# A change to a kernel

A Trainium2 kernel in raw Bass. Each change is traced through the code before it is run; then its result is given, and at the end why.

## The inputs

From the reference program:

~~~python
kernel_name = 'mk_adaln_ffn_d2_seqx_r4_f4bc80'
~~~

The reference program's inputs, by name, type and shape:

~~~text
x: float32 [32, 256, 256]
cond_8: float32 [32, 8]
L0_cond_W_up: float32 [8, 512, 256]
L0_cond_b_up: float32 [8, 512]
L0_cond_W_gate: float32 [8, 512, 256]
L0_cond_b_gate: float32 [8, 512]
L0_cond_W_down: float32 [8, 256, 512]
L0_cond_b_down: float32 [8, 256]
L0_ffn_attn_norm_w: float32 [256]
L0_ffn_ffn_norm_w: float32 [256]
L0_ffn_wq: float32 [256, 256]
L0_ffn_wk: float32 [64, 256]
L0_ffn_wv: float32 [64, 256]
L0_ffn_wo: float32 [256, 256]
L0_ffn_gate_w: float32 [8, 256]
L0_ffn_expert_w: float32 [8, 256, 256]
L1_cond_W_base: float32 [256, 256]
L1_cond_b_base: float32 [256]
L1_cond_As: float32 [8, 16, 256]
L1_cond_Bs: float32 [8, 256, 16]
L1_ffn_gate_w: float32 [16, 256]
L1_ffn_Wg: float32 [16, 512, 256]
L1_ffn_Wu: float32 [16, 512, 256]
L1_ffn_Wd: float32 [16, 256, 512]
L1_ffn_Ws_g: float32 [512, 256]
L1_ffn_Ws_u: float32 [512, 256]
L1_ffn_Ws_d: float32 [256, 512]
~~~

## The kernel

This version passes the check below. Parts that the changes do not touch are left out, as marked.

~~~python
from contextlib import ExitStack
import concourse.bass as bass
from concourse import mybir
F32 = mybir.dt.float32
F32R = mybir.dt.float32r
BF16 = mybir.dt.bfloat16
SP, PE = mybir.EngineType.SP, mybir.EngineType.PE
U32 = mybir.dt.uint32
ALU = mybir.AluOpType
ACT = mybir.ActivationFunctionType
AX_X = mybir.AxisListType.X
P = 128
B, S, D = 32, 256, 256
TT = S // P
# ... lines 15 to 18 left out
def until(engine, semaphore, value):
    if not (isinstance(value, int) and value <= 0):
        engine.wait_ge(semaphore, value)
# ... lines 22 to 25 left out
def rolled(engine, first, body, last, written_out=1):
# ... lines 27 to 43 left out
NH, NKV, HD = 16, 4, 16
G = NH // NKV
VW = NKV * HD
HALF = 2 * HD
QB = G // 2
# ... lines 49 to 53 left out
        def sb(name, shape, dt=F32):
            return ctx.enter_context(nc.sbuf_tensor(name, shape, dt))
# ... lines 56 to 58 left out
        self.k_rows = sb("k_rows", [P, 4])
# ... lines 60 to 84 left out
def cond_ffn_phase(nc, sem, x_t, w_ug, w_dn, cond, c0, at, front, norm_w, w_qk, k_rows, w_v, w_o, ident_in, mask_in, place_in, route_consts):
    UG = 2 * KT * H0
    DN = HT0 * D
    with ExitStack() as ctx:
        def sb(name, shape, dt=F32):
            return ctx.enter_context(nc.sbuf_tensor(name, shape, dt))
# ... lines 91 to 103 left out
        dn_hi = [sb(f"dn_hi{p}", [P, DN], F32R) for p in range(2)]
        dn_lo = [sb(f"dn_lo{p}", [P, DN], F32R) for p in range(2)]
# ... lines 106 to 146 left out
        def _(sp):
# ... lines 148 to 196 left out
            for b in range(Front.BATCHES):
                sp.wait_ge(c0_out[b], 16)
                front.load(sp, b)
# ... lines 200 to 208 stand in the diff
        def _(act):
            def x_high(j, par):
# ... lines 211 to 222 left out
            def silu(j, par, q):
# ... lines 224 to 227 left out
                for m in range(2):
                    t = 2 * q + m
                    nc.scalar.activation(act_up[q][:, m, :], ps_up[q][:, m, :], ACT.Silu,
                                         bias=ug_bias[par][:, t:t + 1]).then_inc(silu_done, 1)
# ... lines 232 to 311 left out
        def _(dve):
# ... lines 313 to 354 left out
            def finish(j, par):
# ... lines 356 to 359 left out
                bias = dn_bias[par][:].unsqueeze(1).broadcast_to([P, TT, D])
# ... lines 361 to 391 left out
            def body(j, par, has_prev, has_next):
# ... lines 393 to 407 left out
                elif is_at(j, par, 28):
                    front.mean_squares(dve, 1)
                elif is_at(j, par, 29):
# ... lines 411 to 418 stand in the diff
        @block.tensor
        def _(pe):
# ... lines 421 to 443 left out
            def down(j, par):
# ... lines 445 to 451 left out
                for t in range(TT):
                    for h in range(HT0):
                        toks = slice(t * P, (t + 1) * P)
# ... lines 455 to 491 left out
class Front:
    BATCHES = 2
    def __init__(self, nc, ctx, bank_ctx, sem, at, c0):
        def sb(name, shape, dt=F32):
            return ctx.enter_context(nc.sbuf_tensor(name, shape, dt))
        self.nc, self.at, self.c0 = nc, at, c0
# ... lines 498 to 503 left out
        self.normed = sb("normed", [P, TT, D])
# ... lines 505 to 511 stand in the diff
        self.set_done = sem("front_set_done")
# ... lines 513 to 518 left out
        self.normed_done = sem("normed_done")
# ... lines 520 to 523 left out
        self.k_hi_done = sem("k_hi_done")
# ... lines 525 to 531 stand in the diff
        self.nc.gpsimd.memset(self.minus_half[:], -0.5).then_inc(self.set_done, 1)
        self.nc.gpsimd.memset(self.v[:], 0.0).then_inc(self.set_done, 1)
        pool.wait_ge(self.set_done, 2)
        self.nc.gpsimd.memset(self.v[:, :, :, HD:HD + 1], 1.0).then_inc(self.set_done, 1)
    def load(self, sp, b):
        until(sp, self.normed_done, 2 * b - 2)
        sp.dma_start(self.c0n[b % 2][:], self.c0[b:b + 1].rearrange("b p t d -> (b p) t d")).then_inc(self.c0n_in[b % 2], 16)
    def square_sums(self, act, b):
        act.wait_ge(self.c0n_in[b % 2], 16 * (b // 2) + 16)
        until(act, self.msq_done, b)
        for t in range(TT):
            until(act, self.ssq_done, 2 * b + t)
            self.nc.scalar.activation(self.squares[:], self.c0n[b % 2][:, t, :], ACT.Square, accum_out=self.ssq[:, t:t + 1]).then_inc(self.ssq_done, 1)
    def mean_squares(self, dve, b):
        dve.wait_ge(self.ssq_done, 2 * b + 2)
        until(dve, self.rstd_done, b)
        self.nc.vector.tensor_scalar(self.msq[:], self.ssq[:], 1.0 / D, EPS, ALU.mult, ALU.add).then_inc(self.msq_done, 1)
    def roots(self, pool, b):
        pool.wait_ge(self.msq_done, b + 1)
        until(pool, self.normed_done, 2 * b)
        self.nc.gpsimd.tensor_tensor(self.rstd[:], self.msq[:], self.minus_half[:, 0:TT], ALU.pow).then_inc(self.rstd_done, 1)
    def normalise(self, act, b):
        act.wait_ge(self.rstd_done, b + 1)
        for t in range(TT):
            self.nc.scalar.activation(self.normed[:, t, :], self.c0n[b % 2][:, t, :], ACT.Copy, scale=self.rstd[:, t:t + 1]).then_inc(self.normed_done, 1)
# ... lines 557 to 563 left out
    def norm_high(self, act, b):
        act.wait_ge(self.norm_t_done, b + 1)
        self.nc.scalar.activation(self.nt_hi[:].rearrange("p k s -> p (k s)"), self.piece_b[:], ACT.Copy).then_inc(self.nt_hi_done, 1)
    def norm_low(self, dve, b):
        dve.wait_ge(self.nt_hi_done, b + 1)
        self.nc.vector.tensor_tensor(self.nt_lo[:].rearrange("p k s -> p (k s)"), self.piece_b[:],
                                     self.nt_hi[:].rearrange("p k s -> p (k s)").bitcast(F32), ALU.subtract).then_inc(self.b_free, 1)
    def keys_values(self, pe):
        at, nt_hi, nt_lo = self.at, self.nt_hi, self.nt_lo
# ... lines 573 to 575 left out
        for t in range(TT):
            toks = slice(t * P, (t + 1) * P)
            out = self.piece_b[:, S + t * 2 * VW:S + (t + 1) * 2 * VW]
            beside(self.nc, out, VW, (nt_hi, nt_lo), toks, at.wv, True)
            last = beside_last(self.nc, out, VW, (nt_hi, nt_lo), toks, at.wv)
        last.then_inc(self.kv_done, 1)
# ... lines 582 to 589 stand in the diff
        dve.wait_ge(self.kv_done, b + 1)
        dve.wait_ge(self.k_hi_done, 2 * b + 2)
# ... lines 592 to 601 stand in the diff
            last = exact_product(self.nc, self.piece_a[:, c * S:(c + 1) * S], (at.wqk_hi[:, k, c, :], at.wqk_lo[:, k, c, :]),
                                 (self.nt_hi[:, k, :], self.nt_lo[:, k, :]), k == 0, k == KT - 1)
        if c == QB - 1:
            last.then_inc(self.queries_done, 1)
# ... lines 606 to 623 stand in the diff
    nc.tensor.matmul(out[:, 0:width], lo[:, 0, toks], weights[:, 0, 0:width], start=False, stop=False)
def beside_last(nc, out, width, rows, toks, weights):
# ... lines 626 to 628 left out
def attention_phase(nc, sem, c0, at, front, x, sums, sorted_rows, results, routes, shared, we_source, later_weights, shared_sources, ended):
    with ExitStack() as ctx:
        def sb(name, shape, dt=F32):
            return ctx.enter_context(nc.sbuf_tensor(name, shape, dt))
# ... lines 633 to 636 left out
        piece_a, piece_b, a_free, b_free, normed_done = front.piece_a, front.piece_b, front.a_free, front.b_free, front.normed_done
        c0r = [sb(f"c0r{p}", [P, TT, D]) for p in range(2)]
        x_sb = [sb(f"x_sb{n}", [P, TT, D]) for n in range(4)]
        squares2 = sb("squares2", [P, D])
# ... lines 641 to 649 stand in the diff
        weights_diag1 = [sb(f"weights_diag1_{p}", [P, NKV, G * P]) for p in range(2)]
        weights_diag0 = sb("weights_diag0", [P, NKV, G * P])
# ... lines 652 to 675 left out
        nothing = sb("nothing", [P, 2 * TT, 2])
# ... lines 677 to 695 left out
        rows_word = sb("rows_word", [1, TILES0 // 2])
# ... lines 697 to 702 stand in the diff
        t_hi, t_lo = ([first[:].rearrange("p k (c s) -> p c k s", c=2), rest[:].rearrange("p k c s -> p (k c s)")[:, 0:2 * KT * P].rearrange("p (c k s) -> p c k s", c=2, k=KT),
                       more[:]] for first, rest, more in ((nt_hi, at.wqk_hi, t_more_hi), (nt_lo, at.wqk_lo, t_more_lo)))
# ... lines 705 to 708 left out
        set_done = sem("at_set_done")
# ... lines 710 to 726 left out
        max_hi_done = sem("max_hi_done")
        max_parts_done = [sem(f"max_parts_done{q}") for q in range(2)]
        shift_in = [sem(f"shift_in{q}") for q in range(2)]
        turned_done = [sem(f"at_turned_done{g}") for g in range(NKV)]
# ... lines 731 to 752 left out
        product_done = sem("so_product_done")
# ... lines 754 to 762 stand in the diff
        def later(i, n):
            return i[0], i[1] + n
        def exists(b):
            return not isinstance(b[0], int) or 0 <= 4 * b[0] + b[1] < B
        def times(a, b, c):
            return (4 * a) * b[0] + (a * b[1] + c)
# ... lines 769 to 772 left out
        def pieces_ahead(order, name, i):
            names = [n for n, _, _ in order]
            at_i = 4 * i[0] + i[1]
            whole = sum(0 <= n + off < end for n in range(FIRST, at_i) for _, off, end in order)
            return whole + sum(0 <= at_i + off < end for _, off, end in order[:names.index(name)])
        def per_a(name, i):
            return pieces_ahead(A_ORDER, name, i)
        def per_b(name, i):
            return pieces_ahead(B_ORDER, name, i)
        def slot(round_, g):
            return ring[(4 * round_ + g) % SLOTS]
# ... lines 784 to 792 left out
        def even(i):
# ... lines 794 to 805 left out
        def _(sp):
            def load_to_add(b):
                if exists(later(b, -2)):
                    sp.wait_ge(a_free, per_a("out_proj", b) + 1)
                    alone(sp)
                sp.dma_start(c0r[b[1] % 2][:], c0[bass.ds(times(1, b, 0), 1)].rearrange("b p t d -> (b p) t d")).then_inc(c0r_in[b[1] % 2], 16)
# ... lines 812 to 814 left out
                sp.dma_start(x_sb[n][:], x[bass.ds(times(1, b, 0), 1)].rearrange("b p t d -> (b p) t d")).then_inc(x_in[n], 16)
# ... lines 816 to 826 stand in the diff
                sp.dma_start(sums[bass.ds(times(1, b, 0), 1)].rearrange("b p t d -> (b p) t d"), x_sb[b[1] % 4][:]).then_inc(sum_out[b[1] % 4], 16)
# ... lines 828 to 838 left out
            def load_rows(s):
                if s == 0:
                    sp.wait_ge(turned_done[NKV - 1], 3 * (B - 1))
# ... lines 842 to 849 stand in the diff
                    sp.wait_ge(cleared, 16 * EM)
# ... lines 851 to 858 left out
            def body(i):
# ... lines 860 to 866 left out
                if exists(later(i, -1)):
# ... lines 868 to 879 stand in the diff
                    load_later(i[1] - 12)
            over_batches(body)
            load_to_add((0, B - 1))
            for s in range(STEPS):
# ... lines 884 to 886 left out
                elif s == 4:
                    sp.wait_ge(values_done[1], NKV * (B - 1))
# ... lines 889 to 905 left out
        def _(pool):
# ... lines 907 to 924 left out
            def add_x(b):
                pool.wait_ge(a_free, per_a("out_proj", later(b, 2)) + 1)
                pool.wait_ge(x_in[b[1] % 4], 16 * turn4(b) + 16)
                nc.gpsimd.tensor_tensor(x_sb[b[1] % 4][:], x_sb[b[1] % 4][:], h_sb[b[1] % 4][:], ALU.add).then_inc(sum_done, 1)
            def body(i):
                if exists(i):
# ... lines 931 to 938 stand in the diff
                    keep_earlier(i, 0)
                if exists(later(i, -5)):
                    scatter(later(i, -5), 1)
# ... lines 942 to 953 stand in the diff
                pool.dma_start(results[2 * P * s:2 * P * (s + 1), :].rearrange("(c p) d -> p c d", p=P), done_sb[s % 4]).then_inc(stored[s % 4], 16)
# ... lines 955 to 992 left out
        def _(act):
# ... lines 994 to 1000 left out
            def exps(b, r, h):
                tile = (weights_diag1[b[1] % 2], weights_diag0, weights_full)[r]
                act.wait_ge(turned_done[2 * h], times(3, b, r + 1))
                act.wait_ge(turned_done[2 * h + 1], times(3, b, r + 1))
                nc.scalar.activation(tile[:, 2 * h:2 * h + 2, :], slot_pair(2 * r, h)[:], ACT.Exp).then_inc(exp_done, 2)
# ... lines 1006 to 1008 left out
            def empty_values(i, q):
                act.wait_ge(values_done[q], times(NKV, later(i, -q), NKV))
                nc.scalar.activation(ot_sb[q][:].rearrange("p j s -> p (j s)"), piece_a[:], ACT.Copy).then_inc(a_free, 1)
            def h_high(i):
                act.wait_ge(h_t_done, times(1, i, -1))
                nc.scalar.activation(ht_hi[:].rearrange("p k s -> p (k s)"), piece_b[:], ACT.Copy).then_inc(ht_hi_done, 1)
            def out_high(i):
                act.wait_ge(out_t_done, times(1, i, 0))
                nc.scalar.activation(o_hi[:].rearrange("p k s -> p (k s)"), piece_b[:], ACT.Copy).then_inc(o_hi_done, 1)
            def keep_shift(i):
# ... lines 1019 to 1034 stand in the diff
                    exps(i, 1, 0)
                if has_h:
# ... lines 1037 to 1059 stand in the diff
                    act.wait_ge(routes.we_in, 16 * WE_PARTS)
                    nc.scalar.activation(part_of(routes.we_hi, part), part_of(routes.we, part), ACT.Copy,
                                         scale=at.norm2[:, part // 4:part // 4 + 1]).then_inc(we_hi_done, 1)
            over_batches(body)
            def high(s):
# ... lines 1065 to 1095 left out
        def _(dve):
            def maxima(b, r, h):
                dve.wait_ge(scores_done, times(12, b, 4 * r + 2 * h + 2))
                banks, groups = slot_pair(2 * r + 1, h)[:], slice(2 * h, 2 * h + 2)
                if r < 2:
                    out, src = neg_max[1][:, groups, 2 * r:2 * r + 2], banks.rearrange("p g (j s) -> p g j s", j=2)
                else:
                    out, src = neg_max[0][:, groups, :], banks.rearrange("p g (j s) -> p g j s", j=G)
                nc.vector.tensor_reduce(out, src, AX_X, ALU.max, negate=True).then_inc(max_done, 2)
# ... lines 1105 to 1111 stand in the diff
                dve.wait_ge(max_t_done, times(2, i, 2))
                nc.vector.tensor_copy(shift[0][:], piece_b[0:2 * NH, 0:P]).then_inc(b_free, 1)
            def by_head():
                return piece_a[:].rearrange("p (j g c) -> p j g c", j=G, g=NKV)
            def inverse_sums(i, q):
                dve.wait_ge(heads_done, times(2, i, q - 1))
                nc.vector.reciprocal(rinv[q][:].unsqueeze(3), by_head()[:, :, :, HD:HD + 1]).then_inc(rinv_done, 1)
# ... lines 1119 to 1164 left out
            def odds_and_one(b):
                dve.wait_ge(odds_done, pair_times(1, b, 1))
                nc.vector.tensor_tensor(odds1[:], odds[:], ones[:], ALU.add).then_inc(pick_step, 1)
# ... lines 1168 to 1326 left out
            def move_rows(n):
                if n < 2 * EM - 1:
# ... lines 1329 to 1335 left out
                    nc.vector.tensor_scalar(beyond, routes.row[:], bound[:, e:e + 1], gain[:, e:e + 1], ALU.is_ge, ALU.mult).then_inc(moved_step, 1)
                    dve.wait_ge(moved_step, 2 * n + 1)
                    nc.vector.tensor_tensor(moved[(n + 1) % 2], moved[n % 2] if n else routes.row[:], beyond, ALU.add).then_inc(moved_step, 1)
                elif n == 2 * EM - 1:
# ... lines 1340 to 1347 stand in the diff
                    for t in range(2 * TT):
# ... lines 1349 to 1384 stand in the diff
                if has_before:
                    divide(i, 0)
                if has_h:
                    h_low(i)
                if has_scores:
                    maxima(s, 1, 0)
                if has_before:
# ... lines 1392 to 1408 stand in the diff
                    keep_logits(i)
# ... lines 1410 to 1428 stand in the diff
                for part in weight_parts(i):
                    dve.wait_ge(we_hi_done, part + 1)
                    nc.vector.scalar_tensor_tensor(out=part_of(routes.we_lo, part), in0=part_of(routes.we, part), scalar=at.norm2[:, part // 4:part // 4 + 1],
                                                   in1=part_of(routes.we_hi, part).bitcast(F32), op0=ALU.mult, op1=ALU.subtract).then_inc(we_lo_done, 1)
            nc.vector.memset(ones[:], 1.0).then_inc(ones_done, 1)
# ... lines 1434 to 1440 stand in the diff
                until(dve, product_done, s - 2)
                nc.vector.tensor_tensor(t_lo[s % 3], turned[s % 3], t_hi[s % 3].bitcast(F32), ALU.subtract).then_inc(so_lo_done, 1)
# ... lines 1443 to 1517 left out
        def _(pe):
# ... lines 1519 to 1521 left out
            def scores(i, r):
# ... lines 1523 to 1535 stand in the diff
                    for rest in range(2):
                        for g in range(NKV):
                            rows = slice(32 * g, 32 * g + (HALF if rest else HD))
# ... lines 1539 to 1545 stand in the diff
                        rows = slice(32 * g, 32 * g + 32)
                        out = slot(2 * r + 1, g).rearrange("p (c s) -> p c s", s=keys)[:, :, q * P + 32 * n:(q + 1) * P]
                        last = nc.tensor.matmul(out, at.placeb[rows, n, :], at.maskb[rows, 0:len(heads_), 0:left_], start=False, stop=(n == NKV - 1))
                        if n == NKV - 1:
                            last.then_inc(scores_done, 1)
            def turned_scores(i, r):
                if r == 0:
                    ring_free(times(12, i, 10), times(12, i, 0))
                    pe.wait_ge(shift_in[1], times(32, i, 32))
                elif r == 1:
                    ring_free(times(12, i, 14), times(12, i, 4))
# ... lines 1557 to 1573 stand in the diff
                until(pe, a_free, per_a(name, i))
            def take_b(name, i):
                until(pe, b_free, per_b(name, i))
            def values(i, q):
                b = later(i, -1) if q else i
                take_a(f"values_q{q}", i)
                if q:
                    pe.wait_ge(exp_done, times(12, b, 12))
                    pe.wait_ge(kept_done, times(8, b, 4))
                    parts = ((weights_diag1[b[1] % 2], 1), (weights_full, 0))
                else:
                    pe.wait_ge(kept_done, times(8, b, 8))
# ... lines 1586 to 1592 stand in the diff
            def turn_max(i, q):
                b = later(i, q)
                take_b(f"shift_q{q}", i)
                pe.wait_ge(max_parts_done[q], times(1, b, 1))
                nc.tensor.transpose(piece_b[0:2 * NH, 0:P], max_parts[q][:].rearrange("p h n -> p (h n)").bitcast(F32), at.ident[:]).then_inc(max_t_done, 1)
# ... lines 1598 to 1602 left out
            def turn_rows(src):
                for t in range(TT):
                    for k in range(KT):
                        last = nc.tensor.transpose(piece_b[:, k * S + t * P:k * S + (t + 1) * P], src[:, t, k * P:(k + 1) * P], at.ident[:])
# ... lines 1607 to 1613 stand in the diff
                take_b("h_t", i)
                pe.wait_ge(a_free, per_a("out_proj", i) + 1)
                turn_rows(h_sb[b[1] % 4]).then_inc(h_t_done, 1)
            def turn_out(i):
                take_b("out_t", i)
                pe.wait_ge(a_free, per_a("heads_q1", i) + 1)
# ... lines 1620 to 1627 left out
            def project_out(i):
                take_a("out_proj", i)
                pe.wait_ge(b_free, per_b("out_t", later(i, -1)) + 1)
                for t in range(TT):
                    toks = slice(t * P, (t + 1) * P)
# ... lines 1633 to 1648 left out
            def gate(i, first):
                if first:
                    take_b("route", i)
                pe.wait_ge(b_free, per_b("h_t", i) + 1)
                for t in range(TT):
                    toks = slice(t * P, (t + 1) * P)
                    c = t * 2 * EM
                    beside(nc, piece_b[:, c:c + 2 * EM], EM, (ht_hi, ht_lo), toks, at.gate, True)
# ... lines 1657 to 1670 stand in the diff
                    turn_norm(i)
                if has_before:
# ... lines 1673 to 1679 left out
                if has_scores:
                    scores(i, 1)
                if has_before:
# ... lines 1683 to 1699 stand in the diff
                    values(i, 0)
# ... lines 1701 to 1767 left out
        def sb(name, shape, dt=F32):
            return ctx.enter_context(nc.sbuf_tensor(name, shape, dt))
# ... lines 1770 to 1779 left out
class SharedWeights:
    PARTS = 8
    def __init__(self, nc, ctx, sem):
        def sb(name, shape, dt=F32):
            return ctx.enter_context(nc.sbuf_tensor(name, shape, dt))
# ... lines 1785 to 1787 left out
        self.gu_lo = sb("sh_gu_lo", [P, 2 * KT * H1], F32R)
        self.dn_lo = sb("sh_dn_lo", [P, HT1 * D], F32R)
# ... lines 1790 to 1794 left out
        self.gu_hi = sb("sh_gu_hi", [P, 2 * KT * H1], F32R)
        self.dn_hi = sb("sh_dn_hi", [P, HT1 * D], F32R)
# ... lines 1797 to 1807 left out
    def high(self, act, n):
# ... lines 1809 to 1831 left out
        def sb(name, shape, dt=F32):
            return ctx.enter_context(nc.sbuf_tensor(name, shape, dt))
# ... lines 1834 to 1842 left out
        self.scores = sb("scores", [P, TT, 2 * P])
        self.work = sb("work", [P, GROUPS, S])
        self.vals = sb("vals", [P, GROUPS, CAP])
        self.at = sb("at", [P, GROUPS, CAP], U32)
        self.rows = sb("rows", [P, GROUPS, CAP])
        self.rows_t = sb("rows_t", [P, GROUPS, CAP])
        self.row0_in = sem("tk_row0_in")
        self.soft_step, self.expd_done, self.turned_done, self.work_set = each("soft_step"), each("expd_done"), each("turned_done"), each("work_set")
# ... lines 1851 to 1858 left out
        first, last = self.SETS[s]
# ... lines 1860 to 1886 left out
        first, last = self.SETS[s]
# ... lines 1888 to 1915 left out
        first, last = self.SETS[s]
# ... lines 1917 to 1929 left out
class FirstExpert:
# ... lines 1931 to 1935 left out
        self.toks = routes.we[:, 1, HT1 * D:2 * HT1 * D].rearrange("p (c d) -> p c d", d=D)
        self.gu_hi = routes.we_hi[:, 0, :]
        self.gu_lo = routes.we_hi[:, 1, :]
# ... lines 1939 to 1947 left out
    def high(self, act, n):
# ... lines 1949 to 1963 left out
    def gather(self, pool, c, toks, hs_rows, parts=range(4)):
# ... lines 1965 to 1972 left out
        def sb(name, shape, dt=F32):
            return ctx.enter_context(nc.sbuf_tensor(name, shape, dt))
# ... lines 1975 to 1979 left out
        gu_hi, gu_lo, dn_hi, dn_lo = shared.gu_hi, shared.gu_lo, shared.dn_hi, shared.dn_lo
# ... lines 1981 to 2469 left out
def experts_phase(nc, sem, hs_rows, slot_row, slot_weight, w_gu, w_dn, first_expert, eo, ident, out_rows, out_out):
    GU = 2 * KT * H1
    DN = HT1 * D
    CT = TILES // 2
    CN = CT * P
    with ExitStack() as ctx:
        def sb(name, shape, dt=F32):
            return ctx.enter_context(nc.sbuf_tensor(name, shape, dt))
# ... lines 2478 to 2480 left out
        gu_hi = [first_expert.gu_hi, sb("gu_hi1", [P, GU], F32R)]
        gu_lo = [first_expert.gu_lo, sb("gu_lo1", [P, GU], F32R)]
        dn_hi = [sb(f"ex_dn_hi{p}", [P, DN], F32R) for p in range(2)]
        dn_lo = [sb(f"ex_dn_lo{p}", [P, DN], F32R) for p in range(2)]
# ... lines 2485 to 2487 left out
        toks = [first_expert.toks, sb("toks1", [P, CT, D])]
# ... lines 2489 to 2533 left out
            def load(e):
                until(sp, gu_hi_done, e)
                until(sp, gu_lo_done, e)
                sp.dma_start(gu_raw[:], w_gu[bass.ds(e, 1)].rearrange("e p n -> (e p) n")).then_inc(gu_in, 16)
                until(sp, dn_hi_done, e)
                until(sp, dn_lo_done, e)
                sp.dma_start(dn_raw[:], w_dn[bass.ds(e, 1)].rearrange("e p n -> (e p) n")).then_inc(dn_in, 16)
# ... lines 2541 to 2764 left out
        def sem(name):
            return ctx.enter_context(nc.semaphore(name))
# ... lines 2767 to 2774 left out
        rows = "b s d -> (b s) d"
        moe_w_in, expert_gu_in, expert_d_in = (sem(n) for n in ("moe_w_in", "expert_gu_in", "expert_d_in"))
        at = AttentionConstants(nc, ctx, sem)
# ... lines 2778 to 2785 left out
        front = Front(nc, ctx, front_banks, passing_later_sem, at, c0)
# ... lines 2787 to 2819 left out
    later = np.arange(P)[None, :] > np.arange(P)[:, None]
    q_rows = a[F0 + "wq"].reshape(NKV, QB, HALF, D).swapaxes(0, 1)
    k_rows = np.zeros((1, NKV, HALF, D), np.float32)
# ... lines 2823 to 2875 left out
~~~

## The check

Each version is built for the chip and then run in the instruction-level simulator with its race detector on. The run must end, and the outputs must be finite and agree with the reference within bounds. A version can fail by a data race, a semaphore race, a deadlock, NaN or inf, wrong values, a read of memory that it has not written, or a refusal by the build. The simulator fills memory that was never written with NaN and refuses most reads of bytes that still belong to an earlier tile.

## Change 1, to the kernel above

~~~diff
--- before.py
+++ after.py
@@ -200,9 +200,7 @@
             for j in range(PAIRS - WRITTEN_OUT, PAIRS):
                 load_pair(j)
             load_down(PAIRS - 1, 1)
-            sp.wait_ge(front.q_lo_done, 1)
-            sp.wait_ge(front.a_free, 1)
-            front.move_heads(sp, front.q_t[:])
+            front.move_high(sp, 0, front.q_t[:])
             sp.wait_ge(c0_done, B)
             sp.dma_start(c0[B - 1:B].rearrange("b p t d -> (b p) t d"), c0_sb[1][:]).then_inc(c0_last, 16)
         @block.scalar
@@ -411,8 +409,7 @@
                     front.norm_low(dve, 0)
                 elif is_at(j, par, 30):
                     front.keep_kv(dve, 0, front.k_t, front.v)
-                    for c in range(QB):
-                        front.low_q(dve, 0, front.q_t, c)
+                    front.low_q(dve, 0, front.q_t)
             def last():
                 finish(PAIRS - 1, 1)
             rolled(dve, first, body, last, WRITTEN_OUT)
@@ -505,7 +502,7 @@
         self.nt_hi = sb("nt_hi", [P, KT, S], F32R)
         self.nt_lo = sb("nt_lo", [P, KT, S], F32R)
         self.q_t = sb("q_t0", [P, 2, G, S], F32R)
-        self.k_t = sb("k_t0", [P, 3, S], F32R)
+        self.k_t = [sb(f"k_t0_{m}", [P, S], F32R)[:] for m in range(3)]
         self.v = sb("v0", [P, TT, NKV, 32])
         self.piece_a = bank_ctx.enter_context(nc.psum_tensor("piece_a", [P, 512], F32))
         self.piece_b = bank_ctx.enter_context(nc.psum_tensor("piece_b", [P, 512], F32))
@@ -525,7 +522,7 @@
         self.k_odd_done = sem("k_odd_done")
         self.q_hi_done = sem("q_hi_done")
         self.q_lo_done = sem("q_lo_done")
-        self.heads_in = sem("heads_in")
+        self.heads_in = [sem(f"heads_in{p}") for p in range(2)]
         self.a_free = sem("a_free")
         self.b_free = sem("b_free")
     def set(self, pool):
@@ -582,8 +579,8 @@
     def keep_k(self, act, b, k_t):
         act.wait_ge(self.kv_done, b + 1)
         rows = self.at.k_rows
-        self.nc.scalar.activation(k_t[:, 1, :], self.piece_b[:, 0:S], ACT.Copy).then_inc(self.k_hi_done, 1)
-        self.nc.scalar.activation(k_t[:, 0, :], self.piece_b[:, 0:S], ACT.Identity, bias=rows[:, 0:1], scale=rows[:, 1:2]).then_inc(self.k_hi_done, 1)
+        self.nc.scalar.activation(k_t[1], self.piece_b[:, 0:S], ACT.Copy).then_inc(self.k_hi_done, 1)
+        self.nc.scalar.activation(k_t[0], self.piece_b[:, 0:S], ACT.Identity, bias=rows[:, 0:1], scale=rows[:, 1:2]).then_inc(self.k_hi_done, 1)
     def keep_kv(self, dve, b, k_t, v):
         if b == 0:
             dve.wait_ge(self.set_done, 3)
@@ -592,10 +589,10 @@
         both = self.piece_b[:, S:512].rearrange("p (t a g d) -> p t g d a", t=TT, a=2, g=NKV)
         for t in range(TT):
             self.nc.vector.tensor_reduce(v[:, t, :, 0:HD], both[:, t], AX_X, ALU.add)
-        rows, high = self.at.k_rows, k_t[:, 1, :].bitcast(F32)
-        self.nc.vector.scalar_tensor_tensor(out=k_t[:, 2, :], in0=high, scalar=rows[:, 3:4], in1=self.piece_b[:, 0:S], op0=ALU.mult, op1=ALU.add).then_inc(self.k_odd_done, 1)
+        rows, high = self.at.k_rows, k_t[1].bitcast(F32)
+        self.nc.vector.scalar_tensor_tensor(out=k_t[2], in0=high, scalar=rows[:, 3:4], in1=self.piece_b[:, 0:S], op0=ALU.mult, op1=ALU.add).then_inc(self.k_odd_done, 1)
         dve.wait_ge(self.k_odd_done, b + 1)
-        self.nc.vector.scalar_tensor_tensor(out=k_t[:, 1, :], in0=high, scalar=rows[:, 2:3], in1=self.piece_b[:, 0:S], op0=ALU.mult, op1=ALU.add).then_inc(self.b_free, 1)
+        self.nc.vector.scalar_tensor_tensor(out=k_t[1], in0=high, scalar=rows[:, 2:3], in1=self.piece_b[:, 0:S], op0=ALU.mult, op1=ALU.add).then_inc(self.b_free, 1)
     def queries(self, pe, c):
         at = self.at
         for k in range(KT):
@@ -606,18 +603,24 @@
     def keep_q(self, act, b, q_t):
         act.wait_ge(self.queries_done, b + 1)
         self.nc.scalar.activation(q_t[:, 0, 0:G:2, :], self.piece_a[:].rearrange("p (j s) -> p j s", j=QB), ACT.Copy).then_inc(self.q_hi_done, 1)
-    def low_q(self, dve, b, q_t, c):
+    def low_q(self, dve, b, q_t):
         dve.wait_ge(self.q_hi_done, b + 1)
-        whole = self.piece_a[:, c * S:(c + 1) * S].unsqueeze(1).broadcast_to([P, 2, S])
-        high = q_t[:, 0, 2 * c, :].bitcast(F32).unsqueeze(1).broadcast_to([P, 2, S])
-        self.nc.vector.tensor_tensor(q_t[:, 1, 2 * c:2 * c + 2, :], whole, high, ALU.subtract).then_inc(self.a_free if c == QB - 1 else self.q_lo_done, 1)
-    def move_heads(self, sp, q_t):
+        self.nc.vector.tensor_tensor(q_t[:, 1, 0:G:2, :], self.piece_a[:].rearrange("p (j s) -> p j s", j=QB), q_t[:, 0, 0:G:2, :].bitcast(F32), ALU.subtract).then_inc(self.a_free, 1)
+    def copy_low(self, act, q_t):
+        self.nc.scalar.activation(q_t[:, 1, 1:G:2, :], q_t[:, 1, 0:G:2, :].bitcast(F32), ACT.Copy).then_inc(self.q_lo_done, 1)
+    def move_high(self, sp, b, q_t):
+        sp.wait_ge(self.q_hi_done, b + 1)
         q_t = q_t.bitcast(F32)
         for g in range(NKV):
             even, odd = slice(32 * g, 32 * g + HD), slice(32 * g + HD, 32 * g + HALF)
-            for rest in range(2):
-                sp.dma_start(q_t[even, rest, 1:G:2, :], q_t[odd, 0, 0:G:2, :]).then_inc(self.heads_in, 16)
-            sp.dma_start(q_t[odd, 1, 0:G:2, :], q_t[even, 0, 0:G:2, :]).then_inc(self.heads_in, 16)
+            sp.dma_start(q_t[even, 0, 1:G:2, :], q_t[odd, 0, 0:G:2, :]).then_inc(self.heads_in[b % 2], 16)
+    def move_beside_low(self, sp, b, q_t):
+        sp.wait_ge(self.q_lo_done, b + 1)
+        q_t = q_t.bitcast(F32)
+        for g in range(NKV):
+            even, odd = slice(32 * g, 32 * g + HD), slice(32 * g + HD, 32 * g + HALF)
+            sp.dma_start(q_t[even, 1, 1:G:2, :], q_t[odd, 0, 0:G:2, :]).then_inc(self.heads_in[b % 2], 16)
+            sp.dma_start(q_t[odd, 1, 0:G:2, :], q_t[even, 0, 0:G:2, :]).then_inc(self.heads_in[b % 2], 16)
 def beside(nc, out, width, rows, toks, weights, start):
     hi, lo = rows
     nc.tensor.matmul(out, hi[:, 0, toks], weights[:, 0, :], start=start, stop=False)
@@ -641,9 +644,8 @@
         ssq2 = [sb(f"ssq2_{p}", [P, 2 * TT]) for p in range(2)]
         msq2 = sb("msq2", [P, 2 * TT])
         rstd2 = [sb(f"rstd2_{p}", [P, 2 * TT]) for p in range(2)]
-        q_t = [front.q_t[:], sb("q_t1", [P, 2, G, S], F32R)[:], shared.gu_lo[:].rearrange("p (h j s) -> p h j s", h=2, j=G)]
-        k_t = [front.k_t[:]] + [shared.gu_hi[:, n * 3 * S:(n + 1) * 3 * S].rearrange("p (h s) -> p h s", h=3) for n in range(2)]
-        v = [front.v] + [sb(f"v{n}", [P, TT, NKV, 32]) for n in range(1, 3)]
+        q_t = [front.q_t[:], sb("q_t1", [P, 2, G, S], F32R)[:], *(t[:].rearrange("p (h j s) -> p h j s", h=2, j=G) for t in (shared.gu_lo, shared.gu_hi))]
+        v = [front.v] + [sb(f"v{n}", [P, TT, NKV, 32]) for n in range(1, 4)]
         neg_max = [sb(f"neg_max{q}", [P, NKV, G]) for q in range(2)]
         max_parts = [sb(f"max_parts{q}", [P, 2, NH], F32R) for q in range(2)]
         shift = [sb(f"shift{q}", [2 * NH, P], F32R) for q in range(2)]
@@ -697,6 +699,9 @@
         free_row = sb("free_row", [P, EM], U32)
         t_more_hi = sb("t_more_hi", [P, 2, KT, P], F32R)
         t_more_lo = sb("t_more_lo", [P, 2, KT, P], F32R)
+        more = [t[:].rearrange("p c k s -> p (c k s)") for t in (t_more_hi, t_more_lo)]
+        k_t = [front.k_t, [more[0][:, 0:S], more[0][:, S:2 * S], more[1][:, 0:S]]]
+        k_t += [[t[:, m * S:(m + 1) * S] for m in range(3)] for t in (shared.dn_hi, shared.dn_lo)]
         ring_pairs = [ctx.enter_context(nc.psum_tensor(f"ring{n}", [P, 2, 512], F32)) for n in range(SLOTS // 2)]
         ring = [ring_pairs[n // 2][:, n % 2, :] for n in range(SLOTS)]
         rows_sb = [q_t[n // 4][:, (n // 2) % 2, 2 * (n % 2):2 * (n % 2) + 2, :].bitcast(F32) for n in range(8)]
@@ -754,9 +759,9 @@
         so_kept_done = sem("so_kept_done")
         stored = [sem(f"so_stored{n}") for n in range(4)]
         stored_last = sem("so_stored_last")
-        A_ORDER = (("out_proj", -2, B), ("values_q1", -1, B), ("heads_q0", -1, B), ("heads_q1", -1, B), ("q", 2, B), ("values_q0", 0, B))
-        B_ORDER = (("shift_q0", 0, B), ("norm_t", 2, B), ("h_t", -2, B), ("kv", 2, B), ("route", -2, B + 1), ("shift_q1", 1, B), ("out_t", -1, B))
-        FIRST, START, LAST = -3, -1, B - 1
+        A_ORDER = (("out_proj", -2, B), ("values_q1", -1, B), ("heads_q0", -1, B), ("heads_q1", -1, B), ("q", 3, B), ("values_q0", 0, B))
+        B_ORDER = (("shift_q0", 0, B), ("norm_t", 3, B), ("h_t", -2, B), ("kv", 3, B), ("shift_q1", 1, B), ("route", -2, B + 1), ("out_t", -1, B))
+        FIRST, START, LAST = -3, -2, B - 1
         LIST_A, LIST_B, MOVES = 20, 27, 39
         WE_PARTS = 8
         PICKS, ROWS = 17, 4
@@ -816,11 +821,7 @@
             def move_shift(b, q):
                 sp.wait_ge(b_free, per_b(f"shift_q{q}", later(b, -q)) + 1)
                 for h in range(2):
-                    sp.dma_start(q_t[b[1] % 3].bitcast(F32)[HD + h:P:32, 0, :, q * P:(q + 1) * P], shift[q][h * NH:(h + 1) * NH, :].bitcast(F32)).then_inc(shift_in[q], 16)
-            def move_heads(i):
-                sp.wait_ge(front.q_lo_done, i[1] + 3)
-                sp.wait_ge(a_free, per_a("q", i) + 1)
-                front.move_heads(sp, q_t[(i[1] + 2) % 3])
+                    sp.dma_start(q_t[b[1] % 4].bitcast(F32)[HD + h:P:32, 0, :, q * P:(q + 1) * P], shift[q][h * NH:(h + 1) * NH, :].bitcast(F32)).then_inc(shift_in[q], 16)
             def store(b):
                 sp.wait_ge(sum_done, times(1, b, 1))
                 alone(sp)
@@ -842,8 +843,6 @@
                     sp.wait_ge(list_a_step, LIST_A)
                     for p in range(2):
                         sp.wait_ge(scattered[p], 64 * ((COUNTED + 1) // 2))
-                if s == 4:
-                    sp.wait_ge(turned_done[NKV - 1], 3 * B)
                 if s == EARLY_STEPS:
                     sp.wait_ge(list_b_step, LIST_B)
                     sp.wait_ge(zeros_out, 16 * EM)
@@ -868,12 +867,14 @@
                     load_to_add(later(i, -1))
                 if exists(later(i, -3)):
                     store(later(i, -3))
-                if exists(later(i, 4)):
-                    front.load(sp, i[1] + 4)
+                if exists(later(i, 5)):
+                    front.load(sp, i[1] + 5)
+                if exists(later(i, 2)):
+                    front.move_beside_low(sp, i[1] + 2, q_t[(i[1] + 2) % 4])
                 if exists(later(i, 1)):
                     move_shift(later(i, 1), 1)
-                if exists(later(i, 2)):
-                    move_heads(i)
+                if exists(later(i, 3)):
+                    front.move_high(sp, i[1] + 3, q_t[(i[1] + 3) % 4])
                 if 0 <= i[1] - 4 < EM:
                     clear_spare_tile(i[1] - 4)
                 if 0 <= i[1] - 12 < WE_PARTS + len(later_weights):
@@ -931,8 +932,8 @@
                     keep_earlier(i, 1)
                 if exists(later(i, -5)):
                     scatter(later(i, -5), 0)
-                if exists(later(i, 3)):
-                    front.roots(pool, i[1] + 3)
+                if exists(later(i, 4)):
+                    front.roots(pool, i[1] + 4)
                 if even(i) and exists(later(i, -4)):
                     roots2(later(i, -4))
                 if exists(i):
@@ -942,12 +943,12 @@
                 if exists(later(i, -2)):
                     add_x(later(i, -2))
             nc.gpsimd.memset(zeros[:], 0.0).then_inc(zeros_set, 1)
-            for n in range(1, 3):
+            for n in range(1, 4):
                 nc.gpsimd.memset(v[n][:], 0.0).then_inc(set_done, 1)
-            pool.wait_ge(set_done, 2)
-            for n in range(1, 3):
+            pool.wait_ge(set_done, 3)
+            for n in range(1, 4):
                 nc.gpsimd.memset(v[n][:, :, :, HD:HD + 1], 1.0).then_inc(set_done, 1)
-            pool.wait_ge(set_done, 4)
+            pool.wait_ge(set_done, 6)
             over_batches(body)
             def store_done(s):
                 pool.wait_ge(so_kept_done, s + 1)
@@ -1019,16 +1020,19 @@
                 act.wait_ge(max_t_done, times(2, i, 3))
                 nc.scalar.activation(shift[1][:], piece_b[0:2 * NH, 0:P], ACT.Copy).then_inc(b_free, 1)
             def body(i):
-                has, has_before, has_next = exists(i), exists(later(i, -1)), exists(later(i, 2))
+                has, has_before, has_next = exists(i), exists(later(i, -1)), exists(later(i, 3))
                 has_h = exists(later(i, -2))
                 if has:
                     exps(i, 0, 0)
-                if exists(later(i, 3)):
-                    front.square_sums(act, i[1] + 3)
+                if exists(later(i, 2)):
+                    act.wait_ge(a_free, per_a("q", later(i, -1)) + 1)
+                    front.copy_low(act, q_t[(i[1] + 2) % 4])
                 if has:
                     exps(i, 0, 1)
+                if exists(later(i, 4)):
+                    front.square_sums(act, i[1] + 4)
                 if has_next:
-                    front.norm_high(act, i[1] + 2)
+                    front.norm_high(act, i[1] + 3)
                 if has_before:
                     empty_values(i, 1)
                 if has:
@@ -1037,23 +1041,23 @@
                     h_high(i)
                 if has:
                     exps(i, 1, 1)
+                if has_next:
+                    front.keep_k(act, i[1] + 3, k_t[(i[1] + 3) % 4])
+                if has:
+                    exps(i, 2, 0)
+                    exps(i, 2, 1)
+                if exists(later(i, 1)):
+                    keep_shift(i)
+                if has_next:
+                    front.keep_q(act, i[1] + 3, q_t[(i[1] + 3) % 4])
                 if has_h:
                     square_sums2(i, later(i, -2))
-                if has_next:
-                    front.keep_k(act, i[1] + 2, k_t[(i[1] + 2) % 3])
-                    front.keep_q(act, i[1] + 2, q_t[(i[1] + 2) % 3])
-                if has:
-                    exps(i, 2, 0)
-                if exists(later(i, 1)):
-                    keep_shift(i)
-                if has:
-                    exps(i, 2, 1)
+                if exists(later(i, 4)):
+                    front.normalise(act, i[1] + 4)
+                if has_before:
+                    out_high(i)
                 if even(i) and exists(later(i, -4)):
                     second_odds(later(i, -4))
-                if exists(later(i, 3)):
-                    front.normalise(act, i[1] + 3)
-                if has_before:
-                    out_high(i)
                 if has:
                     empty_values(i, 0)
                 for part in weight_parts(i):
@@ -1105,7 +1109,7 @@
             def split_max(b, q):
                 dve.wait_ge(max_done, times(12, b, 8 if q else 12))
                 whole = neg_max[q][:].rearrange("p g j -> p (g j)")
-                nc.vector.tensor_copy(max_parts[q][:, 0, :], whole).then_inc(max_hi_done, 1)
+                nc.vector.tensor_tensor(max_parts[q][:, 0, :], whole, nothing[:, 0, 0:1].broadcast_to([P, NH]), ALU.add).then_inc(max_hi_done, 1)
                 dve.wait_ge(max_hi_done, times(2, b, 1 if q else 2))
                 nc.vector.tensor_tensor(max_parts[q][:, 1, :], whole, max_parts[q][:, 0, :].bitcast(F32), ALU.subtract).then_inc(max_parts_done[q], 1)
             def keep_shift(i):
@@ -1340,8 +1344,8 @@
                     dve.wait_ge(moved_step, 2 * n)
                     nc.vector.tensor_copy(routes.row_at[:], moved[n % 2]).then_inc(moved_step, 1)
             def body(i):
-                has, has_before, has_next, has_scores = exists(i), exists(later(i, -1)), exists(later(i, 2)), exists(later(i, 1))
-                has_h, has_norm = exists(later(i, -2)), exists(later(i, 3))
+                has, has_before, has_next, has_scores = exists(i), exists(later(i, -1)), exists(later(i, 3)), exists(later(i, 1))
+                has_h, has_norm = exists(later(i, -2)), exists(later(i, 4))
                 s, m_pick, m_rows = later(i, 1), later(i, -4), later(i, -5)
                 picks, rows_ = even(i) and exists(m_pick), not even(i) and exists(m_rows)
                 if picks:
@@ -1349,36 +1353,35 @@
                         best(m_pick, t)
                 if rows_:
                     pick_rows(m_rows)
+                if has:
+                    keep_shift(i)
                 if has_h:
                     residual(i)
                 if rows_:
                     sum_rows(m_rows)
-                if has:
-                    keep_shift(i)
                 if is_at(i, B - 1):
                     place_a(1)
                     words_a()
+                if has_scores:
+                    maxima(s, 0, 0)
+                if has_next:
+                    front.norm_low(dve, i[1] + 3)
                 if rows_:
                     rows_to_scatter(m_rows)
+                if has_scores:
+                    maxima(s, 0, 1)
                 if picks:
                     for t in range(2 * TT):
                         best_at(m_pick, t)
-                if has_scores:
-                    maxima(s, 0, 0)
-                if picks:
                     mean_squares2(m_pick)
-                if has_next:
-                    front.norm_low(dve, i[1] + 2)
-                if has_scores:
-                    maxima(s, 0, 1)
                 if rows_:
                     keep_rows(m_rows)
                 if is_at(i, B - 2):
                     count_a()
-                if has_norm:
-                    front.mean_squares(dve, i[1] + 3)
                 if has_before:
                     inverse_sums(i, 0)
+                if has_norm:
+                    front.mean_squares(dve, i[1] + 4)
                 if picks:
                     logit_gap(m_pick)
                     mark(m_pick)
@@ -1392,17 +1395,17 @@
                     inverse_sums(i, 1)
                 if picks:
                     mark_both(m_pick)
+                if has_scores:
+                    maxima(s, 1, 1)
                 if has_before:
                     divide(i, 1)
                 if has_scores:
-                    maxima(s, 1, 1)
-                if has_next:
-                    front.keep_kv(dve, i[1] + 2, k_t[(i[1] + 2) % 3], v[(i[1] + 2) % 3])
-                if has_scores:
                     split_max(s, 1)
                 if has_next:
-                    front.low_q(dve, i[1] + 2, q_t[(i[1] + 2) % 3], 0)
-                    front.low_q(dve, i[1] + 2, q_t[(i[1] + 2) % 3], 1)
+                    front.keep_kv(dve, i[1] + 3, k_t[(i[1] + 3) % 4], v[(i[1] + 3) % 4])
+                    front.low_q(dve, i[1] + 3, q_t[(i[1] + 3) % 4])
+                if has_scores:
+                    maxima(s, 2, 0)
                 if picks:
                     advance_rows(i)
                 if has_h:
@@ -1410,19 +1413,14 @@
                 if picks:
                     scaled_gap(m_pick)
                 if has_scores:
-                    maxima(s, 2, 0)
-                if picks:
-                    odds_and_one(m_pick)
+                    maxima(s, 2, 1)
+                    split_max(s, 0)
                 if has_before:
                     out_low(i)
                 if picks:
+                    odds_and_one(m_pick)
                     first_share(m_pick)
-                if has_scores:
-                    maxima(s, 2, 1)
-                    split_max(s, 0)
-                if picks:
                     scaled_odds(m_pick)
-                if picks:
                     keep_shares(m_pick)
                 if is_at(i, B - 2):
                     place_a(0)
@@ -1434,7 +1432,7 @@
             nc.vector.memset(nothing[:], 0.0).then_inc(ones_done, 1)
             nc.vector.memset(done_of[:], 0.0).then_inc(ones_done, 1)
             dve.wait_ge(ones_done, 3)
-            dve.wait_ge(set_done, 4)
+            dve.wait_ge(set_done, 6)
             over_batches(body)
             def low(s):
                 dve.wait_ge(so_hi_done, s + 1)
@@ -1523,13 +1521,13 @@
                 b = later(i, 1)
                 if r == 0:
                     ring_free(times(12, i, 12), times(12, i, 2))
-                    until(pe, b_free, per_b("kv", later(i, -1)) + 1)
-                    pe.wait_ge(front.heads_in, 48 * NKV * (i[1] + 2))
+                    until(pe, b_free, per_b("kv", later(i, -2)) + 1)
+                    pe.wait_ge(front.heads_in[(i[1] + 1) % 2], 48 * NKV * ((i[1] + 1) // 2 + 1))
                 elif r == 1:
                     ring_free(times(12, i, 16), times(12, i, 4))
                 else:
                     ring_free(times(12, i, 20), times(12, i, 8))
-                n, q = b[1] % 3, 0 if r == 2 else 1
+                n, q = b[1] % 4, 0 if r == 2 else 1
                 keys = (q + 1) * P
                 heads_ = range(2 * r, 2 * r + 2) if q else range(G)
                 for c, j in enumerate(heads_):
@@ -1539,7 +1537,7 @@
                             if r and c == 0 and not rest and g == 2:
                                 until(pe, exp_done, no_more_than(times(12, i, 4 * r + 2), 12 * B))
                             nc.tensor.matmul(slot(2 * r + 1, g)[:, c * keys:(c + 1) * keys], q_t[n][rows, rest, j, q * P:(q + 1) * P],
-                                             k_t[n][rows, 1 + j % 2 if rest else 0, 0:keys], start=(c == 0 and not rest), stop=False)
+                                             k_t[n][1 + j % 2 if rest else 0][rows, 0:keys], start=(c == 0 and not rest), stop=False)
                 for n in range(NKV):
                     left_ = (NKV - n) * 32
                     for g in range(NKV):
@@ -1557,17 +1555,17 @@
                     pe.wait_ge(shift_in[0], times(32, i, 32))
                 else:
                     ring_free(times(12, i, 18), times(12, i, 8))
-                n = i[1] % 3
+                n = i[1] % 4
                 q, k = ((1, 1), (0, 0), (1, 0))[r]
                 toks, keys = slice(q * P, (q + 1) * P), slice(k * P, (k + 1) * P)
                 for g in range(NKV):
                     rows = slice(32 * g, 32 * g + HD + 2)
-                    nc.tensor.matmul(slot(2 * r, g), k_t[n][rows, 0, keys], q_t[n][rows, 0, :, toks], start=True, stop=False)
+                    nc.tensor.matmul(slot(2 * r, g), k_t[n][0][rows, keys], q_t[n][rows, 0, :, toks], start=True, stop=False)
                 for odd in range(2):
                     for g in range(NKV):
                         rows = slice(32 * g, 32 * g + HALF)
                         out = slot(2 * r, g).rearrange("p (j s) -> p j s", j=G)[:, odd:G:2, :]
-                        last = nc.tensor.matmul(out, k_t[n][rows, 1 + odd, keys], q_t[n][rows, 1, odd:G:2, toks], start=False, stop=(odd == 1))
+                        last = nc.tensor.matmul(out, k_t[n][1 + odd][rows, keys], q_t[n][rows, 1, odd:G:2, toks], start=False, stop=(odd == 1))
                         if odd:
                             last.then_inc(turned_done[g], 1)
             def take_a(name, i):
@@ -1586,7 +1584,7 @@
                     parts = ((weights_diag0, 0),)
                 for c, (tile, k) in enumerate(parts):
                     for g in range(NKV):
-                        last = nc.tensor.matmul(piece_a[32 * g:32 * g + 32, :], v[b[1] % 3][:, k, g, :], tile[:, g, :],
+                        last = nc.tensor.matmul(piece_a[32 * g:32 * g + 32, :], v[b[1] % 4][:, k, g, :], tile[:, g, :],
                                                 start=(c == 0), stop=(c == len(parts) - 1))
                         if c == len(parts) - 1:
                             last.then_inc(values_done[q], 1)
@@ -1607,7 +1605,7 @@
                 return last
             def turn_norm(i):
                 take_b("norm_t", i)
-                pe.wait_ge(normed_done, times(2, i, 6))
+                pe.wait_ge(normed_done, times(2, i, 8))
                 turn_rows(normed).then_inc(front.norm_t_done, 1)
             def turn_h(i):
                 b = later(i, -2)
@@ -1657,14 +1655,13 @@
                     last = beside_last(nc, piece_b[:, c:c + 2 * EM], EM, (ht_hi, ht_lo), toks, at.gate)
                 last.then_inc(gate_done, 1)
             def body(i):
-                has, has_before, has_next, has_scores = exists(i), exists(later(i, -1)), exists(later(i, 2)), exists(later(i, 1))
+                has, has_before, has_next, has_scores = exists(i), exists(later(i, -1)), exists(later(i, 3)), exists(later(i, 1))
                 has_h, picks = exists(later(i, -2)), even(i) and exists(later(i, -4))
                 if has:
                     turned_scores(i, 0)
+                    turn_max(i, 0)
                 if has_h:
                     project_out(i)
-                if has:
-                    turn_max(i, 0)
                 if has_scores:
                     scores(i, 0)
                 if has_next:
@@ -1683,17 +1680,18 @@
                     heads(i, 1)
                 if has_next:
                     keys_values(i)
+                if has:
+                    turned_scores(i, 2)
+                if has_next:
                     queries(i, 0)
                     queries(i, 1)
-                if has:
-                    turned_scores(i, 2)
+                if has_scores:
+                    turn_max(i, 1)
+                    scores(i, 2)
                 if picks:
                     prefix(i)
                 if has_h:
                     gate(i, not picks)
-                if has_scores:
-                    turn_max(i, 1)
-                    scores(i, 2)
                 if has_before:
                     turn_out(i)
                 if has:
~~~

### Trace

1. The hunks in order.
- FFN SP tail: waits on `q_lo_done` and `a_free` go; `move_high(sp, 0, ...)` replaces `move_heads`.
- FFN DVE: one `low_q`.
- Front: `k_t` becomes three [P, S] tensors; `heads_in` becomes two semaphores.
- `keep_k`/`keep_kv`: list indexing.
- `low_q`, `copy_low`, `move_high`, `move_beside_low`: the head move is split.
- Attention: `q_t`, `k_t`, `v` go from 3 to 4 buffers, over `gu_lo`, `gu_hi`, `t_more_*`, `dn_hi`, `dn_lo`.
- `A_ORDER`, `B_ORDER`, `START`: front offset 2 becomes 3; `shift_q1` precedes `route`; START -2.
- SP: modulus 4, the `s == 4` wait removed, loads at i+5.
- Pool: roots at i+4; three memset pairs, `set_done` 6.
- ACT, DVE, PE: reordered bodies; `split_max` uses an add with `nothing`.

2. Shapes. `q_t` needs 2·4·256 = 2048 words. `gu_lo` already had this view, and `gu_hi` has the same shape `[P, 2 * KT * H1]`. With KT = 2 this gives H1 = 512, so `dn_hi` is 4·256 = 1024 words against 768 for `k_t`. Each `t_more` has 2·2·128 = 512 words; `more[0]` is cut at 0:256 and 256:512, `more[1]` at 0:256. All fit. Growth is one `v` of 1 KiB per partition.

3. Does the split move give the same tile? Before, the low part went to slots 2c and 2c+1 of half 1. Now `low_q` writes `[:, 1, 0:G:2]` and `copy_low` writes `[:, 1, 1:G:2]` from it. `move_beside_low` overwrites `[odd, 1, 0:G:2]`, which `copy_low` reads, but only after `q_lo_done >= b + 1`, which `copy_low` increments. `move_high` writes `[even, 0, 1:G:2]`, touched by neither. The final content is equal.

4. Does `copy_low` read finished data? In body -2 it handles batch 0: `per_a("q", -3) + 1` = 1, met by the FFN `low_q`. In body 10 it handles batch 12, whose `q` piece is item (9, "q"). The pieces are serial through `take_a`, so the count names that release. It closes.

5. Counts of `heads_in`. A batch gives 4 + 8 DMAs, 12·16 = 192 = 48·NKV. PE in body i waits for batch i+1 on parity (i+1)%2 at 192·((i+1)//2+1). Body -1: parity 0, 192. Body 0: parity 1, 192. Body 30: batch 31, parity 1, 192·16. All match.
Can another batch fill the count? Batch i+3 shares the parity and its `move_high` is issued in SP body i. Before it stands `move_shift(later(i, 1), 1)`, waiting on the release of `shift_q1` of body i. That comes from `turn_max(i, 1)`, issued after `scores(i, 0)` passed its `heads_in` wait. For i = -2 there is no shift move, but batch 1 is the first on parity 1. It closes. This matters because the Trainium skill's DMA page warns that two DMAs in flight on one semaphore make an intermediate count meaningless; here only full, separated counts are waited for.

6. Does a shift write hit rows still being moved? `move_shift` writes partitions HD+h of half 0, all j, which are sources of both moves. It follows `scores` of the body that waited for all 192, through maxima, `split_max`, `turn_max` and `b_free`. Closed.

7. Reuse of the four buffers. `keep_q(i+3)` writes slot (i-1)%4. Its last PE readers are `turned_scores(i-1, 2)`; ACT waited on all four `turned_done` in `exps(i-1, 2, ...)`. `k_t` is the same. `v[(i-1)%4]` is still read by `values(i, 1)`; `keep_kv` waits `kv_done`, raised by `keys_values(i)`. `A_ORDER` puts `values_q1` ahead of `heads_q1`, and `heads(i, 1)` stands before `keys_values(i)` on PE, whose matmuls complete in program order. It closes on the printed order.

8. Startup. Old START -1 with offset +2 began at batch 1; START -2 with +3 does too. Load: -1+4 = 3, -2+5 = 3. Squares: -1+3 = 2, -2+4 = 2. FIRST = -3 now counts batch 0 of `norm_t`, `kv` and `q`, exactly the FFN work. `normed_done` at `times(2, i, 8)` in body -2 is 4, batches 0 and 1. `per_b("kv", -3) + 1` is 2 in body -1: `norm_t` and `kv` of batch 0. The load of batch 2 lies in left-out lines in both versions.

9. `B_ORDER` against PE: `turn_max(i,0)`, `turn_norm`, h, `keys_values`, `turn_max(i,1)`, `prefix`/`gate`, `turn_out`. It matches the new tuple. For `A_ORDER`, `queries` after `heads(i, 1)` and before `values(i, 0)` matches.

10. Is there a cycle? PE `turn_max(i, 1)` needs `keep_kv` (DVE) and `split_max(s, 1)`. DVE does both before `low_q`. `keep_kv` needs `keep_k`, which ACT does right after `exps(i, 1, 1)`. `low_q` needs `keep_q`, which follows ACT `keep_shift`, which needs `turn_max(i, 1)`: already possible. DVE `maxima(s, 2, 0)` needs `scores(i, 2)`, which needs exp count 12i+10 from `exps(i, 2, 0)`, placed before `keep_shift`. `advance_rows` and `keep_logits` follow in PE's `prefix`, `gate` order. `split_max(s, 0)` precedes `out_low`, and `scores(i, 2)` precedes `turn_out`. ACT's `out_high` now precedes `second_odds`, and DVE's `out_low` precedes `odds_and_one`. No cycle.

11. Ring. The rounds on PE remain 0 to 5 in order. Round 4 needs max count 12i+18, given by `maxima(s, 1, 0)`, and exps 12i+8. Neither waits on round 4.

12. Norm chain. `normalise(i+4)` overwrites `normed` read by `turn_norm(i)`; ACT `norm_high(i+3)` waited `norm_t_done` earlier in the body. `load(i+5)` waits 2(i+4), normalise of batch i+3, the last reader of that `c0n`. `roots(i+4)` waits `mean_squares(i+4)`, which needs `square_sums(i+4)` after `exps(i, 0, 1)`; `keep_earlier(i, 0)` standing behind it is needed only for `values(i, 0)`.

13. The removed `s == 4` wait. `rows_sb` lies in `q_t[0]` and `q_t[1]`, now last holding batches 28 and 29. The `s == 0` wait of 3·31 = 93 covers batch 30. Enough. `t_more_*` holds batch 29 and is written at tail step 2 by ACT and DVE, after their waits on batch 31.

14. `split_max`: `nothing[:, 0, 0:1]` is [P, 1], broadcast to [P, NH], zeroed on DVE and waited by `ones_done >= 3`. The sum equals the copy, rounded to F32R on write; the low part is then the remainder. `set_done`: 3 memsets, then 3; waits 3 and 6 agree.

15. `dn_hi` and `dn_lo` are newly borrowed. Where `SharedWeights` fills them, and where `load_later` writes, is left out. `high` is an ACT operation, and after its bodies ACT has passed batch 31's turned scores. An in-loop write cannot be shown.

16. Weighing: no printed line yields a fault. The riskiest new access is the source row of `move_beside_low` beside `move_shift` and the shared parity semaphore, closed by PE's `heads_in` wait ahead of `turn_max(i, 1)`. What remains is the hidden use of `dn_hi`/`dn_lo`. The forecast is a pass.

Verdict before the run: it passes the check (chance of passing: 80 in 100).

### Result

The version passed the check. It also gave the right result on a Trainium2 chip.

## Why change 1 passed

A near version failed with a semaphore race:

~~~text
SemaphoreRace: SP (I-3513) increments semaphore 124:heads_in from 192 to 208 and is not ordered after PE (I-12830)'s wait for it >= 192, which can be met by SP (I-3504) (incremented it to 80), SP (I-3505) (incremented it to 96), SP (I-3506) (incremented it to 112), SP (I-3507) (incremented it to 128), SP (I-3508) (incremented it to 144), SP (I-3509) (incremented it to 160), SP (I-3510) (incremented it to 176), SP (I-3511) (incremented it to 192) and also by SP (I-3505) (incremented it to 96), SP (I-3506) (incremented it to 112), SP (I-3507) (incremented it to 128), SP (I-3508) (incremented it to 144), SP (I-3509) (incremented it to 160), SP (I-3510) (incremented it to 176), SP (I-3511) (incr [cut]
~~~

From that version to this one:

~~~diff
--- before.py
+++ after.py
@@ -523,5 +523,5 @@
         self.q_hi_done = sem("q_hi_done")
         self.q_lo_done = sem("q_lo_done")
-        self.heads_in = sem("heads_in")
+        self.heads_in = [sem(f"heads_in{p}") for p in range(2)]
         self.a_free = sem("a_free")
         self.b_free = sem("b_free")
@@ -614,5 +614,5 @@
         for g in range(NKV):
             even, odd = slice(32 * g, 32 * g + HD), slice(32 * g + HD, 32 * g + HALF)
-            sp.dma_start(q_t[even, 0, 1:G:2, :], q_t[odd, 0, 0:G:2, :]).then_inc(self.heads_in, 16)
+            sp.dma_start(q_t[even, 0, 1:G:2, :], q_t[odd, 0, 0:G:2, :]).then_inc(self.heads_in[b % 2], 16)
     def move_beside_low(self, sp, b, q_t):
         sp.wait_ge(self.q_lo_done, b + 1)
@@ -620,6 +620,6 @@
         for g in range(NKV):
             even, odd = slice(32 * g, 32 * g + HD), slice(32 * g + HD, 32 * g + HALF)
-            sp.dma_start(q_t[even, 1, 1:G:2, :], q_t[odd, 0, 0:G:2, :]).then_inc(self.heads_in, 16)
-            sp.dma_start(q_t[odd, 1, 0:G:2, :], q_t[even, 0, 0:G:2, :]).then_inc(self.heads_in, 16)
+            sp.dma_start(q_t[even, 1, 1:G:2, :], q_t[odd, 0, 0:G:2, :]).then_inc(self.heads_in[b % 2], 16)
+            sp.dma_start(q_t[odd, 1, 0:G:2, :], q_t[even, 0, 0:G:2, :]).then_inc(self.heads_in[b % 2], 16)
 def beside(nc, out, width, rows, toks, weights, start):
     hi, lo = rows
@@ -1523,5 +1523,5 @@
                     ring_free(times(12, i, 12), times(12, i, 2))
                     until(pe, b_free, per_b("kv", later(i, -2)) + 1)
-                    pe.wait_ge(front.heads_in, 48 * NKV * (i[1] + 2))
+                    pe.wait_ge(front.heads_in[(i[1] + 1) % 2], 48 * NKV * ((i[1] + 1) // 2 + 1))
                 elif r == 1:
                     ring_free(times(12, i, 16), times(12, i, 4))
~~~

The change moves query rows in two stages, so DMAs of neighbouring batches are in flight together. SP body -2 issues `move_beside_low` for batch 0 and then `move_high` for batch 1. PE waits for batch 0 only in body -1, and nothing that SP waits on before this `move_high` comes after that wait or after the completion of all of batch 0's DMAs. A `move_shift` between the two moves would not help: in a later body i it waits on `turn_max(i, 1)`, while PE waits for batch i+2 only in body i+1.

The near version counted both batches on one `heads_in`. The message lists I-3504 to I-3511 taking it from 64 to 192, the eight DMAs of batch 0's second stage. Batch 0's twelve DMAs make up the 192, so I-3513, from 192 to 208, is the next on SP: batch 1's first `move_high` DMA. PE's wait for 192 could be met with that increment in place of one of batch 0's, while a piece of batch 0 is still missing. The message states that the increment is not ordered after the wait, and it is not ordered after batch 0's increments either; the Trainium skill's DMA page gives the same danger for two DMAs in flight on one semaphore.

`self.heads_in[b % 2]` separates neighbours. Batches i+1 and i+3 still share a parity, but SP body i issues `move_shift(later(i, 1), 1)` before `move_high` for i+3. That shift waits on the `b_free` release of `turn_max(i, 1)`, which PE issues after `scores(i, 0)` has passed its `heads_in` wait. The thresholds agree: 12 DMAs of 16 give 192, the value of `48 * NKV`, per batch of a parity.

The trace in hindsight. The forecast was right. Step 5 decided it: it recounted 192 per batch, found the next batch on the same parity, and closed it by the `shift_q1` release, with body -2 treated apart. The near run confirms that this was the risky place. Step 2 takes `KT = 2` from a line left out; step 8's load of batch 2 and step 15's use of `dn_hi` and `dn_lo` rest on left-out lines. Step 12's claim that `keep_earlier(i, 0)` is "needed only for `values(i, 0)`" also leans on unprinted code. The pass settles the doubts of steps 8, 12 and 15 for this check; the chip run gave the right result as well.

To carry over. When a change lets DMAs of two neighbouring batches overlap on one completion semaphore, find for each counted wait the first later increment on that semaphore and the wait that holds it back, with the start-up bodies, where a guarding step is skipped, checked apart.
